# A change to a kernel

A Trainium2 kernel in raw Bass. Each change is traced through the code before it is run; then its result is given, and at the end why.

## The inputs

From the reference program:

~~~python
kernel_name = 'mk_adj_ffn_d2_adj_r2_27ba50'
~~~

The reference program's inputs, by name, type and shape:

~~~text
x: float32 [64, 128, 128]
adj: int32 [128, 128]
L0_gnn_W: float32 [8, 128, 16]
L0_gnn_a_src: float32 [8, 16]
L0_gnn_a_dst: float32 [8, 16]
L0_gnn_beta_tilde: float32 []
L0_gnn_W_out: float32 [128, 128]
L0_ffn_Wr: float32 [128, 8]
L0_ffn_W1s: float32 [128, 512]
L0_ffn_b1s: float32 [512]
L0_ffn_W2s: float32 [512, 128]
L0_ffn_b2s: float32 [128]
L0_ffn_W1p: float32 [8, 128, 512]
L0_ffn_b1p: float32 [8, 512]
L0_ffn_W2p: float32 [8, 512, 128]
L0_ffn_b2p: float32 [8, 128]
L1_gnn_mlp1_w: float32 [128, 256]
L1_gnn_mlp1_b: float32 [256]
L1_gnn_mlp2_w: float32 [256, 128]
L1_gnn_mlp2_b: float32 [128]
L1_gnn_W_fc: float32 [256, 256]
L1_gnn_a_fc: float32 [512, 1]
L1_gnn_W_hand: float32 [128, 128]
L1_gnn_a_hand: float32 [256, 1]
L1_ffn_attention_mask: float32 [8, 1, 1, 2048]
L1_ffn_wr: float32 [128, 1]
L1_ffn_br: float32 [1]
L1_ffn_w1: float32 [128, 512]
L1_ffn_b1: float32 [512]
L1_ffn_w2: float32 [512, 128]
L1_ffn_b2: float32 [128]
~~~

## The kernel

This version passes the check below. Parts that the changes do not touch are left out, as marked.

~~~python
from contextlib import ExitStack
import concourse.bass as bass
from concourse import mybir
F32 = mybir.dt.float32
F32R = mybir.dt.float32r
BF16 = mybir.dt.bfloat16
I32 = mybir.dt.int32
ALU = mybir.AluOpType
ACT = mybir.ActivationFunctionType
AX = mybir.AxisListType
P = 128
BATCHES, TOKENS, D = 64, 128, 128
GB = 4
GROUPS = BATCHES // GB
# ... lines 15 to 26 left out
def wait(eng, sem, count):
    if isinstance(count, int) and count <= 0:
        return
    eng.wait_ge(sem, count)
# ... lines 31 to 67 left out
def setup_phase(nc, k, a):
    with ExitStack() as ctx:
        def sb(name, shape, dt=F32):
            return buffer(nc, ctx, name, shape, dt)
        def sem(name):
            return ctx.enter_context(nc.semaphore(name))
# ... lines 74 to 87 left out
        load_w, load_adj = sem("load_w"), sem("load_adj")
        pool_made, diag_made, ones_made, dve_s, act_s, pe_t = (sem("pool_made"), sem("diag_made"), sem("ones_made"), sem("dve_s"),
                                                    sem("act_s"), sem("pe_t"))
# ... lines 91 to 206 left out
def head_attention_phase(nc, k, a):
    with ExitStack() as ctx:
# ... lines 209 to 213 left out
        sem = sems.make
# ... lines 215 to 218 left out
        xn = sb("l0_xn", [P, GB, D])
# ... lines 220 to 249 left out
        names = ("stats", "var", "lnv_done", "rstd_ok", "xn_ok", "xT_ps", "xT_ok", "vs_ps", "vs_ok", "t_ps",
                 "hi_ok", "dg_self", "diag_ok", "dm_ps", "mid_ok", "sp_ok", "us_self", "pk_ok", "bdfg_ok",
                 "vp_ok", "vh_ok", "vr_ok", "vm_ok", "vb_ok", "s_ps", "mi_ok", "pv_ps", "o_read", "heads_ok", "rden_ok",
                 "hn_ok", "hT_ps", "hT_ok", "y_ps", "x_ok",
                 "shift_ok", "sd_ok", "stats_r", "var_r", "lnv_r", "rstd_r", "shift_r", "xr_ok", "rT_ps",
                 "rT_ok", "rT_kept", "xr_kept", "lg_ps", "lg_ok")
        s = {n: sem(n) for n in names}
        def xs(g):
            return k.x[:, bass.ds(g * GB, GB), :]
        def dve_x_stats(dve, g, p):
            if isinstance(g, int):
# ... lines 261 to 263 left out
                elif g % 4 == 0 and g < 6:
# ... lines 265 to 283 left out
        def act_x_apply(act, g, p):
# ... lines 285 to 287 left out
            for b in range(GB):
                ins = nc.scalar.activation(xn[:, b:b + 1, :], k.x[:, bass.ds(g * GB + b, 1), :], ACT.Identity,
                                           scale=rstd[p][:, b:b + 1], bias=shift[p][:, b:b + 1])
            ins.then_inc(s["xn_ok"], 1)
        def pe_x_transpose(pe, g, p):
# ... lines 293 to 295 left out
            for b in range(GB):
                ins = pe.transpose(tT[:, b * P:(b + 1) * P], xn[:, b, :], k.ident[:])
# ... lines 298 to 452 left out
        def act_w_hT(act, g, p):
            wait(act, s["hT_ps"], g + 1)
            wait(act, s["y_ps"], g)
            nc.scalar.copy(hT[:], tT[:]).then_inc(s["hT_ok"], 1)
        def pe_w_project(pe, g, p):
            wait(pe, s["hT_ok"], g + 1)
            wait(pe, s["x_ok"], g)
# ... lines 460 to 462 left out
            ins.then_inc(s["y_ps"], 1)
        def dve_w_add(dve, g, p):
            wait(dve, s["y_ps"], g + 1)
            dve.scalar_tensor_tensor(xs(g), yy[:].rearrange("p (b d) -> p b d", b=GB), 1.0, xs(g),
                                     ALU.mult, ALU.add).then_inc(s["x_ok"], 1)
        def dve_r_stats(dve, g):
            wait(dve, s["x_ok"], g + 1)
# ... lines 470 to 503 left out
        def sp_keep(sp, g):
            wait(sp, s["xr_ok"], g + 1)
            sp.dma_start(k.xn[:, bass.ds(g * GB, GB), :], xr[:]).then_inc(s["xr_kept"], 16)
# ... lines 507 to 700 left out
            @block.scalar
            def _(act):
                exp_ln_tables(nc, act)
                act_x_rstd(act, 0, 0)
                act_x_apply(act, 0, 0)
                slots(act_slot, act)
            @block.gpsimd
            def _(pool):
                slots(pool_slot, pool)
            @block.tensor
            def _(pe):
                slots(pe_slot, pe)
        sems.clear()
def persistent(nc, ctx):
    def sb(name, shape, dt=F32):
        return buffer(nc, ctx, name, shape, dt)
    k = Buffers()
    k.x = sb("x_tok", [P, BATCHES, D])
    k.ident = sb("ident", [P, P])
    k.ones = sb("ones", [P, P])
    k.tri = sb("tri", [P, P])
    k.cap = sb("cap", [P, P])
    k.eps_ln = sb("eps_ln", [P, 1])
    k.eps_prior = sb("eps_prior", [P, 1])
    k.neg_one = sb("neg_one", [P, 1])
    k.w_fc = sb("w_fc", [P, 2, 258])
    k.w_hand = sb("w_hand", [P, D + 2])
    k.w_f2_fc = sb("w_f2_fc", [P, 2, P])
    k.w_f2_hand = sb("w_f2_hand", [P, P])
    k.w_mlp1 = sb("w_mlp1", [P, 256])
    k.w_mlp2 = sb("w_mlp2", [P, 2, D])
    k.fold_a1, k.fold_a2 = sb("fold_a1", [P, 2, 256]), sb("fold_a2", [P, 2, P])
    k.b_mlp1 = sb("b_mlp1", [P, 2])
    k.b_mlp2 = sb("b_mlp2", [P, 1])
    k.w_router = sb("w_router", [P, 8])
    k.w1_shared = sb("w1_shared", [P, 512])
    k.w2_shared = sb("w2_shared", [P, 4, D])
    k.b1_shared = sb("b1_shared", [P, 4])
    k.b2_shared = sb("b2_shared", [P, D])
    k.w1_last = sb("w1_last", [P, 512])
    k.w2_last = sb("w2_last", [P, 4, D])
    k.b1_last = sb("b1_last", [P, 4])
    k.b2_last = sb("b2_last", [P, D])
    k.wr_last = sb("wr_last", [P, 1])
    k.br_last = sb("br_last", [P, 1])
    k.wr_rep = sb("wr_rep", [P, P])
    k.mean_var = sb("mean_var", [P, BATCHES, 2])
    k.slots = sb("slots", [P, 2, BATCHES], I32)
    k.weights = sb("weights", [P, 2, BATCHES])
    k.tile_expert = sb("tile_expert", [1, 72], I32)
    k.rows_in = nc.dram_tensor("slot_rows_in", [72 * 256, D], F32, kind="Internal").ap()
    k.rows_out = nc.dram_tensor("slot_rows_out", [72 * 256, D], F32, kind="Internal").ap()
    k.slots_zeroed = ctx.enter_context(nc.semaphore("slots_zeroed"))
    k.zero_dmas = 9
    k.expert_dmas = 32
    k.experts_loaded = ctx.enter_context(nc.semaphore("experts_loaded"))
    k.late_loads = 19
    k.late_loaded = ctx.enter_context(nc.semaphore("late_loaded"))
    k.x_loaded = [ctx.enter_context(nc.semaphore(f"x_loaded{q}")) for q in range(4)]
    return k
def add_attention_buffers(nc, ctx, k):
    def sb(name, shape, dt=F32):
        return buffer(nc, ctx, name, shape, dt)
    k.diag32, k.zeros = sb("diag32", [P, 32]), sb("zeros", [P, 2048])
    k.sel_s, k.sel_d = sb("sel_s", [P, HB, P], BF16), sb("sel_d", [P, HB, P], BF16)
    k.mT, k.neg_mT, k.neg_uT = sb("mT", [P, P], BF16), sb("neg_mT", [P, P], BF16), sb("neg_uT", [P, P])
    k.w_heads, k.w_outT = sb("w_heads", [P, D + 32]), sb("w_outT", [P, D])
    k.v17 = [sb(f"v17_{p}", [P, HB, VW]) for p in range(2)]
def add_token_buffers(nc, ctx, k):
    def sb(name, shape, dt=F32):
        return buffer(nc, ctx, name, shape, dt)
    k.xn, k.xnT = sb("xn_all", [P, BATCHES, D]), sb("xnT_all", [P, BATCHES, P])
    k.logits = sb("logits", [P, BATCHES, EXPERTS])
def add_expert_buffers(nc, ctx, k):
    k.w_experts = buffer(nc, ctx, "w_experts", [P, 8, 1024 + 4 + 128])
    k.expert = [buffer(nc, ctx, f"expert{q}", [P, 512 + 4 + 128]) for q in range(6)]
    k.expert_in = [ctx.enter_context(nc.semaphore(f"expert_in{q}")) for q in range(6)]
F, FC = 512, 4
TOPK = 2
TILE = 256
TILES = -(-(TOPK * BATCHES * TOKENS // TILE + EXPERTS - 1) // 2) * 2
SLOTS = TILES * TILE
AHEAD = 6
MAX_TILES_OF_ONE = BATCHES * TOKENS // TILE
FETCHED = F + FC + D
EW = FETCHED + F
def router_phase(nc, k, a):
    with ExitStack() as ctx:
        def sb(name, shape, dt=F32):
            return buffer(nc, ctx, "r_" + name, shape, dt)
        def ps(name, shape):
            return ctx.enter_context(nc.psum_tensor("r_" + name, shape, F32))
        def sem(name):
            return ctx.enter_context(nc.semaphore("r_" + name))
        BE = [P, BATCHES, EXPERTS]
        logits, cand, left = k.logits, sb("cand", BE), sb("left", BE)
        first, second, both = sb("first", BE), sb("second", BE), sb("both", BE)
        top = sb("top", [P, 2, BATCHES])
        which = sb("which", [P, 2, BATCHES])
        em8 = sb("em8", [P, EXPERTS])
        k256 = sb("k256", [P, MAX_TILES_OF_ONE])
        tiles_i = sb("tiles_i", [P, TILES])
        tot_b = sb("tot_b", [BATCHES, EXPERTS])
        prefix_rhs = sb("prefix_rhs", [BATCHES, BATCHES, EXPERTS])
        total = sb("total", [P, EXPERTS])
        over = sb("over", [P, EXPERTS, MAX_TILES_OF_ONE])
        n_tiles, end, base = sb("n_tiles", [P, EXPERTS]), sb("end", [P, EXPERTS]), sb("base", [P, EXPERTS])
        upto = sb("upto", [P, EXPERTS, EXPERTS])
        slot_f = sb("slot_f", [P, 2, BATCHES])
        past = sb("past", [1, TILES, EXPERTS])
        tile_e = sb("tile_e", [1, TILES])
        prefix = ps("prefix", [P, BATCHES * EXPERTS])
        counts = ps("counts", [P, 512])
        s = {n: sem(n) for n in (
            "iota", "d", "e", "tot_ps", "pre_ps")}
        def over_experts(ap):
            return ap.unsqueeze(2).to_broadcast(BE)
        with nc.Block() as block:
            @block.sync
            def _(sp):
                for e in range(EXPERTS):
                    def load(dst, src):
                        sp.dma_start(dst, src, allow_slow_non_contiguous=True).then_inc(k.experts_loaded, 16)
                    load(k.w_experts[:, e, 0:F], a["L0_ffn_W1p"][e])
                    load(k.w_experts[:, e, F:F + FC], a["L0_ffn_b1p"][e].rearrange("(c p) -> p c", p=P))
                    load(k.w_experts[:, e, F + FC:FETCHED], a["L0_ffn_b2p"][e].partition_broadcast(P))
                    load(k.w_experts[:, e, FETCHED:EW].rearrange("p (c n) -> p c n", c=FC),
                         a["L0_ffn_W2p"][e].rearrange("(c p) n -> p c n", p=P))
            @block.gpsimd
            def _(pool):
                pool.iota(em8[:], [[1, EXPERTS]], base=-EXPERTS, channel_multiplier=0,
                          allow_small_or_imprecise_dtypes=True)
                pool.iota(k256[:], [[TILE, MAX_TILES_OF_ONE]], base=0, channel_multiplier=0,
                          allow_small_or_imprecise_dtypes=True)
                pool.iota(tiles_i[:], [[1, TILES]], base=0, channel_multiplier=0,
                          allow_small_or_imprecise_dtypes=True).then_inc(s["iota"], 1)
            @block.scalar
            def _(act):
                exp_ln_tables(nc, act)
                act.wait_ge(s["d"], 11)
                nc.scalar.activation(top[:, 1], which[:, 0], ACT.Exp).then_inc(s["e"], 1)
            @block.tensor
            def _(pe):
                pe.wait_ge(s["d"], 10)
                for e in range(EXPERTS):
                    pe.matmul(counts[0:BATCHES, e:e + 1], both[:, :, e], k.ones[:, 0:1], start=(e == 0),
                              stop=(e == EXPERTS - 1), skip_group_check=True)
                pe.matmul(prefix[:], k.tri[:], both[:].rearrange("p b e -> p (b e)"), start=True, stop=False,
                          skip_group_check=True).then_inc(s["tot_ps"], 1)
                pe.wait_ge(s["d"], 16)
                pe.matmul(prefix[:], k.ones[0:BATCHES, :], prefix_rhs[:].rearrange("p b e -> p (b e)"),
                          start=False, stop=True, skip_group_check=True)
                pe.matmul(counts[:, 64:64 + EXPERTS], k.ones[0:BATCHES, :], tot_b[:], start=True, stop=True)\
                    .then_inc(s["pre_ps"], 1)
            @block.vector
            def _(dve):
                n = [0]
                def chain(ins):
                    n[0] += 1
                    ins.then_inc(s["d"], 1)
                    dve.wait_ge(s["d"], n[0])
                dve.wait_ge(s["iota"], 1)
                e_of = em8[:].unsqueeze(1).to_broadcast(BE)
                chain(dve.tensor_reduce(top[:, 0], logits[:], AX.X, ALU.max))
                chain(dve.tensor_tensor(cand[:], logits[:], over_experts(top[:, 0]), ALU.is_equal))
                chain(dve.tensor_tensor(cand[:], cand[:], e_of, ALU.mult))
                chain(dve.tensor_reduce(which[:, 0], cand[:], AX.X, ALU.min))
                chain(dve.tensor_tensor(first[:], over_experts(which[:, 0]), e_of, ALU.is_equal))
                chain(dve.scalar_tensor_tensor(left[:], first[:], -BIG, logits[:], ALU.mult, ALU.add))
                dve.tensor_reduce(top[:, 1], left[:], AX.X, ALU.max).then_inc(s["e"], 1)
                dve.wait_ge(s["e"], 1)
                chain(dve.tensor_tensor(cand[:], left[:], over_experts(top[:, 1]), ALU.is_equal))
                dve.tensor_tensor(cand[:], cand[:], e_of, ALU.mult).then_inc(s["e"], 1)
                dve.wait_ge(s["e"], 2)
                chain(dve.tensor_reduce(which[:, 1], cand[:], AX.X, ALU.min))
                chain(dve.tensor_tensor(second[:], over_experts(which[:, 1]), e_of, ALU.is_equal))
                chain(dve.tensor_tensor(both[:], first[:], second[:], ALU.add))
                chain(dve.tensor_tensor(which[:, 0], top[:, 1], top[:, 0], ALU.subtract))
                dve.wait_ge(s["e"], 3)
                chain(dve.tensor_scalar(top[:, 0], top[:, 1], 1.0, None, ALU.add))
                chain(dve.reciprocal(k.weights[:, 0], top[:, 0]))
                chain(dve.tensor_tensor(k.weights[:, 1], top[:, 1], k.weights[:, 0], ALU.mult))
                dve.wait_ge(s["tot_ps"], 1)
                chain(dve.tensor_copy(tot_b[:], counts[0:BATCHES, 0:EXPERTS]))
                chain(dve.tensor_tensor(prefix_rhs[:],
                                        k.tri[0:BATCHES, 0:BATCHES].unsqueeze(2)
                                        .to_broadcast([BATCHES, BATCHES, EXPERTS]),
                                        tot_b[:].unsqueeze(1).to_broadcast([BATCHES, BATCHES, EXPERTS]),
                                        ALU.mult))
                dve.wait_ge(s["pre_ps"], 1)
                chain(dve.tensor_copy(total[:], counts[:, 64:64 + EXPERTS]))
                OV = [P, EXPERTS, MAX_TILES_OF_ONE]
                chain(dve.tensor_tensor(over[:], total[:].unsqueeze(2).to_broadcast(OV),
                                        k256[:].unsqueeze(1).to_broadcast(OV), ALU.is_gt))
                chain(dve.tensor_reduce(n_tiles[:], over[:], AX.X, ALU.add))
                EE = [P, EXPERTS, EXPERTS]
                chain(dve.tensor_tensor(upto[:], em8[:].unsqueeze(2).to_broadcast(EE),
                                        em8[:].unsqueeze(1).to_broadcast(EE), ALU.is_ge))
                chain(dve.tensor_tensor(upto[:], upto[:], n_tiles[:].unsqueeze(1).to_broadcast(EE), ALU.mult))
                chain(dve.tensor_reduce(end[:], upto[:], AX.X, ALU.add))
                chain(dve.tensor_tensor(base[:], end[:], n_tiles[:], ALU.subtract))
                chain(dve.tensor_scalar(base[:], base[:], float(TILE), None, ALU.mult))
                chain(dve.tensor_tensor(left[:], prefix[:].rearrange("p (b e) -> p b e", b=BATCHES),
                                        base[:].unsqueeze(1).to_broadcast(BE), ALU.add))
                dve.tensor_tensor(first[:], first[:], left[:], ALU.mult)
                chain(dve.tensor_tensor(second[:], second[:], left[:], ALU.mult))
                dve.tensor_reduce(slot_f[:, 0], first[:], AX.X, ALU.add)
                chain(dve.tensor_reduce(slot_f[:, 1], second[:], AX.X, ALU.add))
                chain(dve.tensor_copy(k.slots[:], slot_f[:]))
                TE = [1, TILES, EXPERTS]
                chain(dve.tensor_tensor(past[:], tiles_i[0:1].unsqueeze(2).to_broadcast(TE),
                                        end[0:1].unsqueeze(1).to_broadcast(TE), ALU.is_ge))
                chain(dve.tensor_reduce(tile_e[:], past[:], AX.X, ALU.add))
                chain(dve.tensor_scalar(tile_e[:], tile_e[:], float(EXPERTS - 1), None, ALU.min))
                chain(dve.tensor_copy(k.tile_expert[:], tile_e[:]))
def expert_of(eng, k, t):
    return eng.value_load(k.tile_expert[0:1, bass.ds(t, 1)], min_val=0, max_val=EXPERTS - 1)
def fetch_expert(sp, k, t, q):
    e = expert_of(sp, k, t)
    sp.dma_start(k.expert[q][:], k.w_experts[:, bass.ds(e, 1), 0:FETCHED].rearrange("p o n -> p (o n)"))\
        .then_inc(k.expert_in[q], 16)
def shared_expert_phase(nc, k):
    with ExitStack() as ctx:
        def sb(name, shape, dt=F32):
            return buffer(nc, ctx, "s_" + name, shape, dt)
        def ps(name, shape):
            return ctx.enter_context(nc.psum_tensor("s_" + name, shape, F32))
        def sem(name):
            return ctx.enter_context(nc.semaphore("s_" + name))
        hT = [sb(f"hT{p}", [P, FC, GB * P]) for p in range(2)]
# ... lines 931 to 937 stand in the diff
            for c in range(FC):
                wait(pe, s["h_ok"], (g - 1) * FC + c + 1)
                pe.matmul(hp[:, c, :], k.w1_shared[:, c * P:(c + 1) * P],
                          k.xnT[:, bass.ds(g * GB, GB), :], start=True, stop=True).then_inc(s["h_ps"], 1)
        def pe_down(pe, g, p):
            wait(pe, s["y_read"], g - 1)
            for c in range(FC):
                wait(pe, s["h_ok"], g * FC + c + 1)
                for b in range(GB):
                    ins = pe.matmul(yp[p][:, b * P:(b + 1) * P], hT[p][:, c, b * P:(b + 1) * P], k.w2_shared[:, c, :],
                                    start=(c == 0 and b == 0), stop=(c == FC - 1), skip_group_check=True)
            ins.then_inc(s["y_ps"], 1)
        def act_gelu(act, g, p):
            wait(act, s["y_ps"], g - 1)
            for c in range(FC):
                wait(act, s["h_ps"], g * FC + c + 1)
                nc.scalar.activation(hT[p][:, c, :], hp[:, c, :], ACT.Gelu, bias=k.b1_shared[:, c:c + 1])\
                    .then_inc(s["h_ok"], 1)
        def dve_add(dve, g, p):
            wait(dve, s["y_ps"], g + 1)
            wait(dve, s["x_ok"], g - 1)
            dve.tensor_tensor(yb[p][:], yp[p][:].rearrange("p (b d) -> p b d", b=GB),
                              k.b2_shared[:].unsqueeze(1).to_broadcast([P, GB, D]), ALU.add).then_inc(s["y_read"], 1)
            wait(dve, s["y_read"], g + 1)
            xg = k.x[:, bass.ds(g * GB, GB), :]
            dve.tensor_tensor(xg, xg, yb[p][:], ALU.add).then_inc(s["x_ok"], 1)
        def paired(body, eng):
            for g in range(2):
                body(eng, g, g)
            with eng.Fori(1, GROUPS // 2) as i:
                for p in range(2):
                    body(eng, i * 2 + p, p)
        def pe_slot(pe, g, p):
            if not isinstance(g, int) or g + 1 < GROUPS:
                pe_up(pe, g + 1, 1 - p)
            pe_down(pe, g, p)
        with nc.Block() as block:
            @block.sync
            def _(sp):
                sp.wait_ge(k.experts_loaded, 16 * k.expert_dmas)
                for t in range(AHEAD):
                    fetch_expert(sp, k, t, t)
            @block.tensor
            def _(pe):
                pe_up(pe, 0, 0)
                for g in range(2):
                    pe_slot(pe, g, g)
                with pe.Fori(1, GROUPS // 2 - 1) as i:
                    for p in range(2):
                        pe_slot(pe, i * 2 + p, p)
                for g in range(GROUPS - 2, GROUPS):
                    pe_slot(pe, g, g % 2)
            @block.scalar
            def _(act):
                paired(act_gelu, act)
            @block.vector
            def _(dve):
                n = [0]
                def chain(ins):
                    n[0] += 1
                    ins.then_inc(s["d"], 1)
                    dve.wait_ge(s["d"], n[0])
                for c in range(2):
                    for t in range(2):
                        ins = dve.tensor_tensor(fold_p1[:, c, t], k.w_fc[:, c, 0:256], k.fold_a1[:, t], ALU.mult)
                chain(ins)
                chain(dve.tensor_reduce(fold_1[:], fold_p1[:], AX.X, ALU.add))
                for t in range(2):
                    ins = dve.tensor_tensor(fold_p2[:, t], k.w_hand[:, 0:D], k.fold_a2[:, t], ALU.mult)
                chain(ins)
                chain(dve.tensor_reduce(fold_2[:], fold_p2[:], AX.X, ALU.add))
                dve.tensor_copy(k.w_fc[:, :, 256:258], fold_1[:])
                dve.tensor_copy(k.w_hand[:, D:D + 2], fold_2[:])
                dve.tensor_copy(k.wr_rep[:], k.wr_last[:].to_broadcast([P, P]))
                dve.tensor_copy(k.w_f2_fc[:], fold_1[:, :, 1:2].to_broadcast([P, 2, P]))
                chain(dve.tensor_copy(k.w_f2_hand[:], fold_2[:, 1:2].to_broadcast([P, P])))
                paired(dve_add, dve)
            @block.gpsimd
            def _(pool):
# ... lines 1017 to 1025 stand in the diff
            return buffer(nc, ctx, "e_" + name, shape, dt)
        def ps(name, shape):
            return ctx.enter_context(nc.psum_tensor("e_" + name, shape, F32))
        def sem(name):
            return ctx.enter_context(nc.semaphore("e_" + name))
        H = TILE // P
        U = AHEAD
        wt, w_in = k.expert, k.expert_in
        xt = [sb(f"xt{q}", [P, H, D]) for q in range(U)]
        xh, xl = [[sb(f"x{c}{p}", [P, TILE], F32R) for p in range(2)] for c in "hl"]
        wh, wl = [[sb(f"w{c}{p}", [P, F], F32R) for p in range(2)] for c in "hl"]
        hT = [sb(f"hT{p}", [P, FC, TILE]) for p in range(2)]
        yt = [sb(f"yt{q}", [P, H, D]) for q in range(U)]
        tp = ps("tp", [P, TILE])
        hp = [ps(f"hp{c}", [P, 512]) for c in range(FC)]
        yp = [ps(f"yp{p}", [P, H * D]) for p in range(2)]
        s = {n: sem(n) for n in ("tp_ps", "xh_ok", "xT_ok", "wh_ok", "wl_ok", "h_ps", "h_ok", "y_ps", "y_ok")}
        x_in = [sem(f"x_in{q}") for q in range(U)]
        out = [sem(f"out{q}") for q in range(U)]
        def sp_load(sp, i, q):
            t = i * U + q
            wait(sp, s["tp_ps"], t - U + 1)
            if not isinstance(i, int) or i > 0:
                wait(sp, s["y_ok"], t - U + 1)
            sp.dma_start(xt[q][:], k.rows_in[bass.ds(t * TILE, TILE), :].rearrange("(h p) d -> p h d", p=P))\
                .then_inc(x_in[q], 16)
            if not isinstance(i, int) or i > 0:
                fetch_expert(sp, k, t, q)
        def sp_store(sp, i, q, waits):
            t = i * U + q
            if waits:
                wait(sp, s["y_ok"], t + 1)
            sp.dma_start(k.rows_out[bass.ds(t * TILE, TILE), :].rearrange("(h p) d -> p h d", p=P), yt[q][:])\
                .then_inc(out[q], 16)
        def pe_transpose(pe, i, q):
            t = i * U + q
            wait(pe, x_in[q], i * 16 + 16)
            wait(pe, s["xT_ok"], t)
            for h in range(H):
                ins = pe.transpose(tp[:, h * P:(h + 1) * P], xt[q][:, h, :], k.ident[:])
            ins.then_inc(s["tp_ps"], 1)
        def dve_xT(dve, i, q):
            t = i * U + q
            wait(dve, s["tp_ps"], t + 1)
            wait(dve, s["h_ps"], (t - 1) * FC)
            dve.tensor_copy(xh[q % 2][:], tp[:]).then_inc(s["xh_ok"], 1)
            wait(dve, s["xh_ok"], t + 1)
            dve.tensor_tensor(xl[q % 2][:], tp[:], xh[q % 2][:].bitcast(F32), ALU.subtract).then_inc(s["xT_ok"], 1)
        def act_w_high(act, i, q):
            t = i * U + q
            wait(act, s["h_ps"], (t - 1) * FC)
            wait(act, w_in[q], i * 16 + 16)
            nc.scalar.copy(wh[q % 2][:], wt[q][:, 0:F]).then_inc(s["wh_ok"], 1)
        def dve_w_low(dve, i, q):
            t = i * U + q
            wait(dve, s["wh_ok"], t + 1)
            dve.tensor_tensor(wl[q % 2][:], wt[q][:, 0:F], wh[q % 2][:].bitcast(F32), ALU.subtract)\
                .then_inc(s["wl_ok"], 1)
        def pe_up(pe, i, q):
            t = i * U + q
            wait(pe, s["wl_ok"], t + 1)
            wait(pe, s["xT_ok"], t + 1)
            for c in range(FC):
                wait(pe, s["h_ok"], (t - 1) * FC + c + 1)
                at, out_c = slice(c * P, (c + 1) * P), hp[c][:, 0:TILE]
                pe.matmul(out_c, wh[q % 2][:, at], xh[q % 2][:], start=True, stop=False)
                pe.matmul(out_c, wh[q % 2][:, at], xl[q % 2][:], start=False, stop=False)
                pe.matmul(out_c, wl[q % 2][:, at], xh[q % 2][:], start=False, stop=True).then_inc(s["h_ps"], 1)
        def act_gelu(act, i, q):
            t = i * U + q
            wait(act, s["y_ps"], t - 1)
            for c in range(FC):
                wait(act, s["h_ps"], t * FC + c + 1)
                nc.scalar.activation(hT[q % 2][:, c, :], hp[c][:, 0:TILE], ACT.Gelu,
                                     bias=wt[q][:, F + c:F + c + 1]).then_inc(s["h_ok"], 1)
        def pe_down(pe, i, q):
            t = i * U + q
            e = expert_of(pe, k, t)
            wait(pe, s["y_ok"], t - 1)
            for c in range(FC):
                wait(pe, s["h_ok"], t * FC + c + 1)
# ... lines 1107 to 1110 left out
            ins.then_inc(s["y_ps"], 1)
        def dve_bias(dve, i, q):
            t = i * U + q
            wait(dve, s["y_ps"], t + 1)
# ... lines 1115 to 1138 left out
                sp_load(sp, i + 1, q)
            sp_store(sp, i, q, waits=more < U)
        def tiles(slot, eng):
            for q in range(U):
                slot(eng, 0, q, U)
            with eng.Fori(1, TILES // U - 1) as i:
                for q in range(U):
                    slot(eng, i, q, U)
            for q in range(U):
                slot(eng, TILES // U - 1, q, U - 1 - q)
        with nc.Block() as block:
            @block.sync
            def _(sp):
                sp.wait_ge(k.experts_loaded, 16 * k.expert_dmas)
                for q in range(U):
                    sp_load(sp, 0, q)
                tiles(sp_slot, sp)
                for q in range(U):
                    sp.wait_ge(out[q], 16 * (TILES // U))
            @block.tensor
            def _(pe):
                pe.wait_ge(k.experts_loaded, 16 * k.expert_dmas)
                pe_transpose(pe, 0, 0)
                pe_up(pe, 0, 0)
                pe_transpose(pe, 0, 1)
                tiles(pe_slot, pe)
            @block.vector
            def _(dve):
                for q in range(2):
                    dve_w_low(dve, 0, q)
                    dve_xT(dve, 0, q)
                tiles(dve_slot, dve)
            @block.scalar
            def _(act):
                for q in range(2):
                    act_w_high(act, 0, q)
                act_gelu(act, 0, 0)
                tiles(act_slot, act)
H1, FD = 2, 2 * D
W1C = FD + 1
W1S = FD + 4
W2C = D + 1
def combine_graph_phase(nc, k):
    with ExitStack() as ctx:
        def sb(name, shape, dt=F32):
            return buffer(nc, ctx, "g_" + name, shape, dt)
        def ps(name, shape):
            return ctx.enter_context(nc.psum_tensor("g_" + name, shape, F32))
        def sem(name):
            return ctx.enter_context(nc.semaphore("g_" + name))
        G4 = [P, GB, P]
        y_slot = [sb(f"y{c}", [P, BATCHES, D]) for c in range(TOPK)]
        st, fence, lnv = sb("st", [P, GB, 6]), sb("fence", [P, 1]), sb("lnv", [P, GB])
        mv = [sb(f"mv{p}", [P, GB, 2]) for p in range(2)]
        st4, mv4, fence4 = sb("st4", [P, GB, 6]), sb("mv4", [P, GB, 2]), sb("fence4", [P, 1])
        rstd = [sb(f"rstd{p}", [P, GB]) for p in range(2)]
        xn, xT = sb("xn", G4), sb("xT", [P, GB * P])
        r1T = [sb(f"r1T{p}", [P, H1, GB * P]) for p in range(2)]
        h1 = [sb(f"h1{p}", [P, GB, W1S]) for p in range(2)]
        y1, e1, p1, pn1 = sb("sum1", G4), sb("e1", G4), sb("p1", G4), sb("pn1", G4)
        nmax1, den1, rden1 = sb("nmax1", [P, GB]), sb("den1", [P, GB]), sb("rden1", [P, GB])
        p1T = sb("p1T", [P, GB * P])
        v1, w1, t1, u1 = (sb(n, [P, H1, GB * P]) for n in ("v1", "w1", "t1", "u1"))
        r2T = [sb(f"r2T{p}", [P, GB * P]) for p in range(2)]
        h2 = sb("h2", [P, GB, W2C])
        y2, l2, e2, p2 = sb("sum2", G4), sb("l2", G4), sb("e2", G4), sb("p2", G4)
        nmax2, den2 = sb("nmax2", [P, GB]), sb("den2", [P, GB])
        rden2 = [sb(f"rden2{p}", [P, GB]) for p in range(2)]
        p2T = sb("p2T", [P, GB * P])
        q2, v2, w2, t2, s2 = (sb(n, G4) for n in ("q2", "v2", "w2", "t2", "s2"))
        tb = ps("tb", [P, 512])
        mm = ps("mm", [P, H1, 512])
        hh = ps("hh", [P, 2, 512])
        ff = ps("ff", [P, 512])
        rr = ps("rr", [P, 512])
        av = ps("av", [P, 512])
        s = {n: sem(n) for n in (
            "one_in", "comb", "stats", "var", "lnv_done", "rstd_ok", "xn_ok",
            "xT_ps", "xT_ok", "r1_ps", "r1_ok",
            "h1_ps", "h1_ok", "f1_ps", "y1_ok", "l1_ok", "max1_ok", "p1_ok", "rden1_ok", "pn1_ok", "p1T_ps", "p1T_ok",
# ... lines 1219 to 1242 stand in the diff
                                               k.weights[:, c, bass.ds(g * GB + b, 1)], batch(k.x, g, b),
                                               ALU.mult, ALU.add)
            ins.then_inc(s["one_in"] if c == 0 else s["comb"], 1)
        def dve_n_stats(dve, g, p):
            wait(dve, s["comb"], g + 1)
            dve.memset(fence[:], 0.0)
            layer_norm_stats(dve, lambda b: batch(k.x, g, b).rearrange("p o d -> p (o d)"),
                             st, mv[p], fence, s["stats"], g + 1, s["var"])
        def act_n_rstd(act, g, p):
            wait(act, s["var"], g + 1)
            nc.scalar.activation(lnv[:], mv[p][:, :, 1], ACT.Ln, bias=k.eps_ln[:]).then_inc(s["lnv_done"], 1)
            wait(act, s["lnv_done"], g + 1)
            nc.scalar.activation(rstd[p][:], lnv[:], ACT.Exp, scale=-0.5).then_inc(s["rstd_ok"], 1)
        def dve_n_apply(dve, g, p):
            wait(dve, s["xT_ps"], g)
            wait(dve, s["rstd_ok"], g + 1)
            for b in range(GB):
                ins = dve.tensor_scalar(xn[:, b:b + 1, :], batch(k.x, g, b), mv[p][:, b, 0:1],
                                        rstd[p][:, b:b + 1], ALU.subtract, ALU.mult)
            ins.then_inc(s["xn_ok"], 1)
        def pe_a_transpose(pe, g):
            wait(pe, s["xT_ok"], g)
            wait(pe, s["p1T_ok"], g - 1)
            wait(pe, s["xn_ok"], g + 1)
            for b in range(GB):
                ins = pe.transpose(tb[:, b * P:(b + 1) * P], xn[:, b, :], k.ident[:])
            ins.then_inc(s["xT_ps"], 1)
        def act_a_xT(act, g):
            wait(act, s["xT_ps"], g + 1)
            wait(act, s["r1_ps"], g * H1)
            nc.scalar.copy(xT[:], tb[:]).then_inc(s["xT_ok"], 1)
        def pe_a_dense(pe, g):
            wait(pe, s["t1_ok"], g - 1)
            wait(pe, s["r1_ok"], g * H1)
            wait(pe, s["xT_ok"], g + 1)
            for c in range(H1):
                pe.matmul(mm[:, c, :], k.w_mlp1[:, c * P:(c + 1) * P], xT[:], start=True, stop=True)\
                    .then_inc(s["r1_ps"], 1)
        def act_a_r1(act, g, p):
            wait(act, s["u1_ok"], g - 1)
            for c in range(H1):
                wait(act, s["r1_ps"], g * H1 + c + 1)
                nc.scalar.activation(r1T[p][:, c, :], mm[:, c, :], ACT.Relu, bias=k.b_mlp1[:, c:c + 1])\
                    .then_inc(s["r1_ok"], 1)
        def pe_b_h1(pe, g, p):
            wait(pe, s["r1_ok"], (g + 1) * H1)
            wait(pe, s["h2_ok"], g - 1)
            for b in range(GB):
                wait(pe, s["h1_ok"], g * GB + b - 1)
                for c in range(H1):
                    ins = pe.matmul(hh[:, b % 2, 0:W1C], r1T[p][:, c, b * P:(b + 1) * P], k.w_fc[:, c, 0:W1C],
                                    start=(c == 0), stop=(c == H1 - 1))
                ins.then_inc(s["h1_ps"], 1)
        def pe_b_f2(pe, g, p):
            wait(pe, s["y1_ok"], g)
            wait(pe, s["y2_ok"], g - 1)
            for c in range(H1):
                ins = pe.matmul(ff[:], k.w_f2_fc[:, c, :], r1T[p][:, c, :], start=(c == 0), stop=(c == H1 - 1))
            ins.then_inc(s["f1_ps"], 1)
        def act_b_h1(act, g, p, b):
            if b == 0:
                wait(act, s["av1_ps"], g - 1)
            wait(act, s["h1_ps"], g * GB + b + 1)
            nc.scalar.copy(h1[p][:, b, 0:W1C], hh[:, b % 2, 0:W1C]).then_inc(s["h1_ok"], 1)
        def act_b_sum(act, g, p):
            wait(act, s["l1_ok"], g)
            wait(act, s["h1_ok"], (g + 1) * GB)
            wait(act, s["f1_ps"], g + 1)
            for b in range(GB):
                ins = nc.scalar.activation(y1[:, b, :], ff[:, b * P:(b + 1) * P], ACT.Identity,
                                           bias=h1[p][:, b, FD:W1C])
            ins.then_inc(s["y1_ok"], 1)
        def dve_b_leaky(dve, g):
            wait(dve, s["p1_ok"], g)
            wait(dve, s["y1_ok"], g + 1)
            dve.scalar_tensor_tensor(e1[:], y1[:], 0.2, y1[:], ALU.mult, ALU.max).then_inc(s["l1_ok"], 1)
            wait(dve, s["l1_ok"], g + 1)
            dve.tensor_reduce(nmax1[:], e1[:], AX.X, ALU.max, negate=True).then_inc(s["max1_ok"], 1)
        def act_b_exp(act, g):
            wait(act, s["pn1_ok"], g)
# ... lines 1323 to 1473 left out
        def dve_e_out(dve, g):
# ... lines 1475 to 1477 left out
            wait(dve, s["x_ok"], g)
# ... lines 1479 to 1481 left out
        def dve_e_add(dve, g):
            wait(dve, s["s2_ok"], g + 1)
            xg = k.x[:, bass.ds(g * GB, GB), :]
            dve.scalar_tensor_tensor(xg, s2[:], 0.0, xg, ALU.max, ALU.add).then_inc(s["x_ok"], 1)
        def dve_e_stats(dve, g):
            wait(dve, s["x_ok"], g + 1)
# ... lines 1488 to 1493 left out
        def pe_slot(pe, g, half, p, on):
# ... lines 1495 to 1517 left out
        def act_slot(act, g, half, p, on):
# ... lines 1519 to 1556 left out
        def dve_slot(dve, g, half, p, on):
# ... lines 1558 to 1576 left out
            if on["n"]:
                dve_n_combine(dve, g + 4, half + 2, p, 0)
            if on["b"]:
                dve_b_rden(dve, g + 2)
            if on["n"]:
                dve_n_combine(dve, g + 4, half + 2, p, 1)
# ... lines 1583 to 1627 left out
def last_ffn_phase(nc, k, out):
    KEPT = max(1, TOKENS // 2) - 1
    FC = 4
    with ExitStack() as ctx:
# ... lines 1632 to 1635 left out
        def sem(name):
            return ctx.enter_context(nc.semaphore("f_" + name))
        G4 = [P, GB, P]
        lnv, rstd = sb("lnv", [P, BATCHES]), sb("rstd", [P, BATCHES])
        shift = sb("shift", [P, BATCHES])
        fence = [sb(f"fence{p}", [P, 1]) for p in range(2)]
        before = sb("before", [P, P])
        xn = [sb(f"xn{p}", G4) for p in range(2)]
# ... lines 1644 to 1648 left out
        gate = sb("gate", [P, BATCHES])
# ... lines 1650 to 1655 left out
        s = {n: sem(n) for n in (
            "made", "lnv_done", "rstd_ok", "shift_ok", "xn_ok", "x_sum", "xT_ps", "xh_ok", "xT_ok", "split", "w_ps", "wb_ok", "wd_ok", "wt_ok",
            "eq_ok", "gt_ok", "rank_ok", "gate_ok", "h_ps", "h_ok", "y_ps", "yb_ok", "out_ok")}
        stored = [sem(f"stored{p}") for p in range(2)]
        def batch(ap, g, b):
            return ap[:, bass.ds(g * GB + b, 1), :]
        def act_apply(act, g, p):
# ... lines 1663 to 1665 left out
            for b in range(GB):
                at = bass.ds(g * GB + b, 1)
                ins = nc.scalar.activation(xn[p][:, b:b + 1, :], batch(k.x, g, b), ACT.Identity,
                                           scale=rstd[:, at], bias=shift[:, at])
            ins.then_inc(s["xn_ok"], 1)
        def dve_sum(dve, g, p):
            wait(dve, s["xn_ok"], g + 1)
            xg = k.x[:, bass.ds(g * GB, GB), :]
            dve.tensor_tensor(xg, xg, xn[p][:], ALU.add).then_inc(s["x_sum"], 1)
        def pe_transpose(pe, g, p):
            wait(pe, s["xT_ok"], g)
            wait(pe, s["xn_ok"], g + 1)
            for b in range(GB):
                ins = pe.transpose(tb[:, b * P:(b + 1) * P], xn[p][:, b, :], k.ident[:])
            ins.then_inc(s["xT_ps"], 1)
        def act_xT(act, g, p):
            wait(act, s["h_ps"], (g - 1) * FC)
# ... lines 1683 to 1725 left out
        def pe_up(pe, g, p):
            wait(pe, s["xT_ok"], g + 1)
            for c in range(FC):
                wait(pe, s["h_ok"], (g - 1) * FC + c + 1)
                at = slice(c * P, (c + 1) * P)
                pe_product(pe, hp[:, c, :], w1h[:, at], w1l[:, at], p).then_inc(s["h_ps"], 1)
        def act_gelu(act, g, p):
            wait(act, s["y_ps"], g - 1)
            for c in range(FC):
                wait(act, s["h_ps"], g * FC + c + 1)
                nc.scalar.activation(hT[p][:, c, :], hp[:, c, :], ACT.Gelu_apprx_tanh, bias=k.b1_last[:, c:c + 1])\
                    .then_inc(s["h_ok"], 1)
        def pe_down(pe, g, p):
            wait(pe, s["yb_ok"], g - 1)
            for c in range(FC):
                wait(pe, s["h_ok"], g * FC + c + 1)
# ... lines 1742 to 1744 left out
            ins.then_inc(s["y_ps"], 1)
        def dve_out(dve, g, half, p):
            wait(dve, s["out_ok"], g)
            wait(dve, s["y_ps"], g + 1)
            dve.tensor_tensor(yb[:], yp[p][:].rearrange("p (b d) -> p b d", b=GB),
                              k.b2_last[:].unsqueeze(1).to_broadcast(G4), ALU.add).then_inc(s["yb_ok"], 1)
            wait(dve, stored[p], half * 16)
# ... lines 1752 to 1769 left out
        def pe_slot(pe, g, half, p):
# ... lines 1771 to 1778 left out
        def act_slot(act, g, half, p):
# ... lines 1780 to 1787 left out
        def dve_slot(dve, g, half, p):
            if runs(g - 1):
                dve_out(dve, g - 1, half - 1 + p, 1 - p)
# ... lines 1791 to 1860 left out
def kernel(**inputs):
# ... lines 1862 to 1873 left out
    out = nc.dram_tensor("out_0_dram", (BATCHES, TOKENS, D), _mybir.dt.float32, kind="ExternalOutput").ap()
# ... lines 1875 to 1877 left out
~~~

## The check

Each version is built for the chip and then run in the instruction-level simulator with its race detector on. The run must end, and the outputs must be finite and agree with the reference within bounds. A version can fail by a data race, a semaphore race, a deadlock, NaN or inf, wrong values, a read of memory that it has not written, or a refusal by the build. The simulator fills memory that was never written with NaN and refuses most reads of bytes that still belong to an earlier tile.

## Change 1, to the kernel above

~~~diff
--- before.py
+++ after.py
@@ -931,7 +931,8 @@
         yb = [sb(f"yb{p}", [P, GB, D]) for p in range(2)]
         hp = ps("hp", [P, FC, 512])
         yp = [ps(f"yp{p}", [P, 512]) for p in range(2)]
-        s = {n: sem(n) for n in ("h_ps", "h_ok", "y_ps", "y_read", "x_ok", "scattered", "d")}
+        s = {n: sem(n) for n in ("h_ps", "h_ok", "y_ps", "y_read", "x_ok", "d")}
+        scattered = [sem(f"scattered{c}") for c in range(TOPK)]
         fold_p1, fold_1 = sb("fold_p1", [P, 2, 2, 256]), sb("fold_1", [P, 2, 2])
         fold_p2, fold_2 = sb("fold_p2", [P, 2, P]), sb("fold_2", [P, 2])
         def pe_up(pe, g, p):
@@ -1017,9 +1018,11 @@
                 pool.wait_ge(k.slots_zeroed, 16 * k.zero_dmas)
                 for b in range(BATCHES):
                     for c in range(TOPK):
+                        wait(pool, scattered[c], 16 * b)
                         pool.indirect_dma_start(k.rows_in, bass.IndirectOffsetOnAxis(ap=k.slots[:, c, b:b + 1], axis=0),
-                                                k.xn[:, b, :], None).then_inc(s["scattered"], 16)
-                pool.wait_ge(s["scattered"], 16 * TOPK * BATCHES)
+                                                k.xn[:, b, :], None).then_inc(scattered[c], 16)
+                for c in range(TOPK):
+                    pool.wait_ge(scattered[c], 16 * BATCHES)
 def routed_experts_phase(nc, k):
     with ExitStack() as ctx:
         def sb(name, shape, dt=F32):
@@ -1219,24 +1222,24 @@
             "av1_ps", "v1_ok", "v1_cut", "w1_ok", "t1_ok", "u1_ok", "r2_ps", "r2_ok",
             "h2_ps", "h2_ok", "f2_ps", "y2_ok", "l2_ok", "e2_ok", "max2_ok", "p2_ok", "rden2_ok", "p2T_ps", "p2T_ok",
             "r2T_ps", "av2_ps", "q2_ok", "v2_ok", "v2_cut", "w2_ok", "t2_ok", "s2_ok", "x_ok", "stats4", "var4", "kept4")}
-        gathered = [sem(f"gathered{p}") for p in range(2)]
-        PER_GROUP = 16 * TOPK * GB
+        gathered = [[sem(f"gathered{p}{c}") for c in range(TOPK)] for p in range(2)]
         def full(count, g, ahead):
             return count(min(g + ahead, GROUPS - 1) + 1) if isinstance(g, int) else count(g + ahead + 1)
         def batch(ap, g, b):
             return ap[:, bass.ds(g * GB + b, 1), :]
         def pool_gather(pool, g, which):
             for n in which:
-                if n == 0:
-                    wait(pool, gathered[g % 2], PER_GROUP * (g // 2))
                 b, c = g * GB + n // TOPK, n % TOPK
+                if n < TOPK:
+                    wait(pool, gathered[1 - g % 2][c], 16 * GB * ((g + 1) // 2))
+                else:
+                    wait(pool, gathered[g % 2][c], 16 * (GB * (g // 2) + n // TOPK))
                 pool.indirect_dma_start(y_slot[c][:, b, :], None, k.rows_out,
                                         bass.IndirectOffsetOnAxis(ap=k.slots[:, c, b:b + 1], axis=0))\
-                    .then_inc(gathered[g % 2], 16)
+                    .then_inc(gathered[g % 2][c], 16)
         def dve_n_combine(dve, g, half, p, c):
-            if c == 0:
-                wait(dve, gathered[p], (half + 1) * PER_GROUP)
-            else:
+            wait(dve, gathered[p][c], (half + 1) * 16 * GB)
+            if c == 1:
                 wait(dve, s["one_in"], g + 1)
             for b in range(GB):
                 ins = dve.scalar_tensor_tensor(batch(k.x, g, b), batch(y_slot[c], g, b),
~~~

### Trace

1. The hunks in order.
- Hunk 1 (`shared_expert_phase`): drops `"scattered"` from `s` and makes `scattered`, a list of TOPK=2 semaphores.
- Hunk 2 (pool block of that phase): adds a wait of `16 * b` on `scattered[c]` before each scatter, increments `scattered[c]`, and replaces the one closing wait with two.
- Hunk 3 (`combine_graph_phase`): `gathered` becomes a 2x2 list indexed by group parity and c. `PER_GROUP` goes. `pool_gather` waits before every gather and increments `gathered[g % 2][c]`. `dve_n_combine` waits on `gathered[p][c]` for both c.
- No buffer, bank, shape or engine changes.

2. Scatter counts. The loop is b outer, c inner, with `.then_inc(scattered[c], 16)`.
- b=0: `wait(pool, scattered[c], 0)` returns at once by `count <= 0`, so both c are issued.
- b=1, c=0 needs `scattered[0]` at 16, which the b=0 scatter supplies.
- b=32 needs 512, given by scatters 0 to 31.
- b=63 needs 1008 from 63 scatters.
- The closing wait is `16 * BATCHES` = 1024 = 64 x 16 on each semaphore.
Every increment is already issued on the same queue before the wait that needs it, so no wait starves.

3. Could partial completions of two scatters meet one wait? The Trainium skill, on DMA, says that two DMAs in flight sharing a semaphore can fill each other's count, and that only the full increment means landed. Here scatter b on `scattered[c]` is issued only once 16b has arrived, which takes all b earlier ones in full. One DMA per semaphore is in flight, so each value has a single meaning.

4. Do the two scatters in flight, c=0 and c=1, touch the same rows? `first` and `second` mark different experts. Their slots come from prefix and base, and the change does not alter them. The change only narrows the overlap, since more pairs are ordered than before. The source `k.xn[:, b, :]` is only read. `k.slots` is written in the router phase and keeps its guard. Before the first scatter, `pool.wait_ge(k.slots_zeroed, 16 * k.zero_dmas)` still stands.

5. Is the removed name read elsewhere? The shared phase is printed whole around the hunk: `pe_up`, `pe_down`, `act_gelu`, `dve_add` and the vector chain use h_ps, h_ok, y_ps, y_read, x_ok and d. None uses `s["scattered"]`. In the combine phase the printed users of `gathered` are `pool_gather` and `dve_n_combine`, both converted. The callers of `pool_gather`, lines 1583 to 1627, are left out.

6. Gather waits for n below TOPK, where c = n: `wait(pool, gathered[1 - g % 2][c], 16 * GB * ((g + 1) // 2))`.
- g=0: 64 x 0 = 0, skipped.
- g=1: `gathered[0][c]` at 64 x 1. Group 0 issues four gathers per c, giving 64.
- g=2: `gathered[1][c]` at 64 x (3//2) = 64, which is group 1.
- g=3: `gathered[0][c]` at 64 x 2 = 128, which is groups 0 and 2.
- g=8: `gathered[1][c]` at 64 x 4 = 256, from groups 1, 3, 5, 7.
- g=15: `gathered[0][c]` at 64 x 8 = 512, from groups 0, 2, ..., 14.
Each means exactly that group g-1 has ended for that c.

7. Gather waits for n of 2 and above: `16 * (GB * (g // 2) + n // TOPK)` on its own semaphore.
- g=0, n=2 (c=0): 16 x 1, the n=0 gather.
- g=0, n=7 (c=1): 16 x 3, after n=1, 3, 5.
- g=7, n=4 (c=0): 16 x (12 + 2) = 224. Groups 1, 3, 5 give 192 and n=0, 2 of group 7 give 32.
- g=15, n=7: 16 x (28 + 3) = 496. Groups 1 to 13 of odd parity give 7 x 64 = 448, plus 48.
The values agree. `b, c = ...` now stands before the first use of c.

8. Does the first gather of a group overlap an older DMA on its own semaphore? Group 2, n=0 increments `gathered[0][0]` but waits on `gathered[1][0]`. Its predecessor on `gathered[0][0]` is the last c=0 gather of group 0. Group 1's n=0 waited for `gathered[0][0]` at 64 on the same queue, so that one was complete. Thus again a single DMA is in flight per semaphore.

9. Can the `which` subsets deadlock the chain? A gather waits only for lower batch numbers of the same c. Any call order that rises in g and n satisfies it. The calls are left out. g must be a Python integer there, since `gathered[g % 2]` already indexed a list with it, so no register enters the new count arithmetic.

10. The vector side: `wait(dve, gathered[p][c], (half + 1) * 16 * GB)`.
- g=0 (half 0, p 0): 64 on each c, which group 0 gives.
- The slot call passes `g + 4, half + 2, p`, so g=2*half+p holds. With g=5 in the slot (half 2, p 1), it combines group 9 and waits for (4 + 1) x 64 = 320; groups 1, 3, 5, 7, 9 give 320.
- g=15: 8 x 64 = 512.
Could group g+2's increments meet the wait early? Its first increment needs group g+1 complete, and that needed group g complete. They cannot.

11. With c=0 now waiting only for its own half, who covers `y_slot[1]`? For c=1 the new wait on `gathered[p][1]` precedes `batch(y_slot[c], g, b)`, and `wait(dve, s["one_in"], g + 1)` still follows under `if c == 1`. The RAW on `k.x` between the two combines therefore stays ordered, and both halves of `y_slot` are waited for before their reads.

12. Cross waits and the end of the phase. The printed gather code waits on nothing that the vector engine increments. `y_slot` has its own place for every batch, so no reuse needs a guard. The vector waits reach 512 on all four gather semaphores (groups 14 and 15), so every increment is waited for before the phase closes.

13. Semaphore budget. The combine phase holds 53 named plus 4 instead of 2, and 7 persistent ones stand beside them: 64, with 256 on the core, of which some are reserved. The shared phase nets one more.

14. Weighing. Neither change introduces a memory access; both add order. The riskiest new point is the combine's c=0 read of `y_slot[0]` after a wait on only half of the gathers. It is closed by the `gathered[p][c]` wait of 64 per group and by the one-in-flight chain. The residual doubt is the unseen callers of `pool_gather` and any unseen use of `PER_GROUP`. The forecast is that the version passes.

Verdict before the run: it passes the check (chance of passing: 91 in 100).

### Result

The version passed the check. It also gave the right result on a Trainium2 chip.

## Why change 1 passed

A near version failed with a semaphore race:

~~~text
SemaphoreRace: Pool (I-5354) waits for semaphore $131 s_scattered >= 16, which can be met by Pool (I-5348) (incremented it to 16) and also by Pool (I-5351) (incremented it to 32): on hardware the wait may pass after either.
~~~

From that version to this one (the hunks that bear on the fault; one other is left out):

~~~diff
--- before.py
+++ after.py
@@ -933,5 +932,6 @@
         hp = ps("hp", [P, FC, 512])
         yp = [ps(f"yp{p}", [P, 512]) for p in range(2)]
-        s = {n: sem(n) for n in ("h_ps", "h_ok", "y_ps", "y_read", "x_ok", "scattered", "d")}
+        s = {n: sem(n) for n in ("h_ps", "h_ok", "y_ps", "y_read", "x_ok", "d")}
+        scattered = [sem(f"scattered{c}") for c in range(TOPK)]
         fold_p1, fold_1 = sb("fold_p1", [P, 2, 2, 256]), sb("fold_1", [P, 2, 2])
         fold_p2, fold_2 = sb("fold_p2", [P, 2, P]), sb("fold_2", [P, 2])
@@ -1019,8 +1019,9 @@
                 for b in range(BATCHES):
                     for c in range(TOPK):
-                        wait(pool, s["scattered"], 16 * (b * TOPK + c - IN_FLIGHT + 1))
+                        wait(pool, scattered[c], 16 * b)
                         pool.indirect_dma_start(k.rows_in, bass.IndirectOffsetOnAxis(ap=k.slots[:, c, b:b + 1], axis=0),
-                                                k.xn[:, b, :], None).then_inc(s["scattered"], 16)
-                pool.wait_ge(s["scattered"], 16 * TOPK * BATCHES)
+                                                k.xn[:, b, :], None).then_inc(scattered[c], 16)
+                for c in range(TOPK):
+                    pool.wait_ge(scattered[c], 16 * BATCHES)
 def routed_experts_phase(nc, k):
     with ExitStack() as ctx:
@@ -1222,6 +1223,5 @@
             "h2_ps", "h2_ok", "f2_ps", "y2_ok", "l2_ok", "e2_ok", "max2_ok", "p2_ok", "rden2_ok", "p2T_ps", "p2T_ok",
             "r2T_ps", "av2_ps", "q2_ok", "v2_ok", "v2_cut", "w2_ok", "t2_ok", "s2_ok", "x_ok", "stats4", "var4", "kept4")}
-        gathered = [sem(f"gathered{p}") for p in range(2)]
-        PER_GROUP = 16 * TOPK * GB
+        gathered = [[sem(f"gathered{p}{c}") for c in range(TOPK)] for p in range(2)]
         def full(count, g, ahead):
             return count(min(g + ahead, GROUPS - 1) + 1) if isinstance(g, int) else count(g + ahead + 1)
@@ -1230,18 +1230,15 @@
         def pool_gather(pool, g, which):
             for n in which:
-                if n == 0:
-                    wait(pool, gathered[g % 2], PER_GROUP * (g // 2))
-                elif n < IN_FLIGHT:
-                    wait(pool, gathered[1 - g % 2], PER_GROUP * ((g + 1) // 2))
+                b, c = g * GB + n // TOPK, n % TOPK
+                if n < TOPK:
+                    wait(pool, gathered[1 - g % 2][c], 16 * GB * ((g + 1) // 2))
                 else:
-                    wait(pool, gathered[g % 2], PER_GROUP * (g // 2) + 16 * (n - IN_FLIGHT + 1))
-                b, c = g * GB + n // TOPK, n % TOPK
+                    wait(pool, gathered[g % 2][c], 16 * (GB * (g // 2) + n // TOPK))
                 pool.indirect_dma_start(y_slot[c][:, b, :], None, k.rows_out,
                                         bass.IndirectOffsetOnAxis(ap=k.slots[:, c, b:b + 1], axis=0))\
-                    .then_inc(gathered[g % 2], 16)
+                    .then_inc(gathered[g % 2][c], 16)
         def dve_n_combine(dve, g, half, p, c):
-            if c == 0:
-                wait(dve, gathered[p], (half + 1) * PER_GROUP)
-            else:
+            wait(dve, gathered[p][c], (half + 1) * 16 * GB)
+            if c == 1:
                 wait(dve, s["one_in"], g + 1)
             for b in range(GB):
~~~

Pacing with two DMAs in flight is where this could most easily break. The near version paced on one shared semaphore: `wait(pool, s["scattered"], 16 * (b * TOPK + c - IN_FLIGHT + 1))`. The line that sets `IN_FLIGHT` is not printed; the message, with two increments that can meet a wait for 16, fits a value of 2. At b=1, c=0 the wait is then 16 × (2 − 2 + 1) = 16, while both b=0 scatters may be running. The message names this wait (I-5354, >= 16), and says I-5348 or I-5351 can meet it. The Trainium skill on DMA says why that matters: the SDMA engines finish independently, so two DMAs in flight on one semaphore can fill each other's count.

The passing version keeps two in flight but gives each c its own semaphore. `wait(pool, scattered[c], 16 * b)` admits scatter b only after all b earlier ones on `scattered[c]` have fully landed, so each value has one source.

The gathers follow the same rule. Inside a group, `16 * (GB * (g // 2) + n // TOPK)` waits for the previous gather of the same c. At a group start, the wait on `gathered[1 - g % 2][c]` reaches the whole of group g−1. `dve_n_combine` waits on `gathered[p][c]`, which group g+2 cannot raise before group g is complete.

The kernel before the change shared `s["scattered"]` too, but waited only once, for the full total of 16 × 2 × 64 = 2048, so no partial sum was tested.

The trace in hindsight. The forecast was right, for the right cause. Step 3 decided it, with steps 6 to 8 and 10 doing the same for the gathers; their counts recompute. Step 14 is false in "both add order": the old c=0 wait, `(half + 1) * PER_GROUP`, covered the gathers of both c, 128 per group, while the new one counts 64 of its own c, so vector's c=0 combine lost its order against the group's last c=1 gather. Step 11 had closed that with the new c=1 wait. Steps 5 and 9 rested on the left-out callers of `pool_gather`; the pass settles that they use no removed name and cause no deadlock in the simulator. The correct chip run is separate evidence.

To carry over. When waits are added to keep N DMAs in flight, check that every increment which an intermediate wait does not count is ordered after that wait or after the increments it counts; at most one DMA in flight per semaphore is enough for that, and so is a wait that needs the full total of everything issued on it.
